# A change to a kernel

A Trainium2 kernel in Tile for eight cores. Each change is traced through the code before it is run; then its result is given, and at the end why.

## The inputs

From the reference program:

~~~python
kernel_name = 'mk_conv_seq_d2_conv_nchw512_f4ee38'
~~~

The reference program's inputs, by name, type and shape, before any split over the cores:

~~~text
x: bfloat16 [8, 512, 32, 32]
L0_conv_gn_weight: bfloat16 [512]
L0_conv_gn_bias: bfloat16 [512]
L0_conv_w_qkv: bfloat16 [1536, 512]
L0_conv_b_qkv: bfloat16 [1536]
L0_conv_w_proj: bfloat16 [512, 512]
L0_conv_b_proj: bfloat16 [512]
L1_conv_gamma: bfloat16 [512]
L1_conv_beta: bfloat16 [512]
L1_conv_q_w: bfloat16 [512, 512]
L1_conv_q_b: bfloat16 [512]
L1_conv_k_w: bfloat16 [512, 512]
L1_conv_k_b: bfloat16 [512]
L1_conv_v_w: bfloat16 [512, 512]
L1_conv_v_b: bfloat16 [512]
L1_conv_p_w: bfloat16 [512, 512]
L1_conv_p_b: bfloat16 [512]
~~~

## The kernel

This version passes the check below.

~~~python
from collections import deque
from contextlib import ExitStack
from concourse import bass, mybir
from concourse.libnrt import PhysicalAddress, logical_to_physical_core_id
from concourse.kernels.custom_comms.operand import get_peer_info
ET = mybir.EngineType
AF = mybir.ActivationFunctionType
OP = mybir.AluOpType
BF = mybir.dt.bfloat16
F32 = mybir.dt.float32
I32 = mybir.dt.int32
T = 1024
C = 512
LIM_LO = 2.0 ** -40
LIM_HI = 2.0 ** 40
def input_shard_spec():
    eight = ("core_a", "core_b", "hbm")
    return {"x": (eight, None, None, None), "L0_conv_w_proj": (eight, None), "L1_conv_k_w": (None, eight), "L1_conv_p_w": (eight, None)}
def make_identity(nc, t):
    nc.gpsimd.memset(t, 1.0)
    nc.gpsimd.affine_select(out=t, in_=t, pattern=[[-1, 128]], compare_op=OP.is_equal, fill=0.0, base=0, channel_multiplier=1)
def make_blocks(nc, t, size, value):
    n = 128 // size
    v = t.rearrange("p (g i) -> p g i", i=size)
    nc.gpsimd.memset(t, value)
    nc.gpsimd.affine_select(out=v, in_=v, pattern=[[-size, n], [0, size]], compare_op=OP.is_ge, fill=0.0, base=0, channel_multiplier=1)
    nc.gpsimd.affine_select(out=v, in_=v, pattern=[[size, n], [0, size]], compare_op=OP.is_ge, fill=0.0, base=size - 1, channel_multiplier=-1)
def kernel(tc, ins, outs):
    nc = tc.nc
    out = outs[0]
    ov = out.rearrange("b (ct p) h w -> p b ct (h w)", p=128)
    x_d = ins["x"].rearrange("b (ct p) h w -> p (b ct) (h w)", p=128)
    CH = 256
    NCH = T // CH
    with ExitStack() as es:
        const = es.enter_context(tc.tile_pool(name="const", bufs=1))
        work = es.enter_context(tc.tile_pool(name="work", bufs=1))
        pp = es.enter_context(tc.tile_pool(name="pp", bufs=4))
        pc = es.enter_context(tc.tile_pool(name="pc", bufs=2))
        small = es.enter_context(tc.tile_pool(name="small", bufs=4))
        psS = es.enter_context(tc.tile_pool(name="psS", bufs=3, space=bass.MemoryType.PSUM))
        psM = es.enter_context(tc.tile_pool(name="psM", bufs=2, space=bass.MemoryType.PSUM))
        es.enter_context(tc.manual_schedule(engines={ET.PE, ET.DVE, ET.Activation}))
        x = work.tile([128, 4, T], BF, name="x")
        for ct in range(4):
            (nc.sync if ct % 2 == 0 else nc.scalar).dma_start(out=x[:, ct], in_=x_d[:, ct])
        bq = ins["L0_conv_b_qkv"].rearrange("(hp h2 three j) -> three hp h2 j", h2=2, three=3, j=64)
        GW, GB, BQ, BP, GAM, BET, QB, VB2, PB, BV = range(10)
        names = {GW: "L0_conv_gn_weight", GB: "L0_conv_gn_bias", BP: "L0_conv_b_proj", GAM: "L1_conv_gamma", BET: "L1_conv_beta",
                 QB: "L1_conv_q_b", VB2: "L1_conv_v_b", PB: "L1_conv_p_b"}
        rows_a = const.tile([12, 128], BF, name="rows_a")
        rows_b = const.tile([28, 128], BF, name="rows_b")
        def load_vec(eng, i):
            dst = rows_a[4 * i:4 * i + 4, :] if i < 3 else rows_b[4 * i - 12:4 * i - 8, :]
            if i in names:
                eng.dma_start(out=dst, in_=ins[names[i]].rearrange("(a b) -> a b", b=128))
            else:
                eng.dma_start(out=dst.rearrange("a (h2 j) -> a h2 j", h2=2), in_=bq[0 if i == BQ else 2])
        load_vec(nc.sync, GW)
        load_vec(nc.sync, GB)
        load_vec(nc.sync, BQ)
        wr = work.tile([128, 4, C], BF, name="wr")
        nc.sync.dma_start(out=wr[:], in_=ins["L0_conv_w_qkv"].rearrange("(h x) c -> x h c", x=192)[0:128, 0:4])
        own = work.tile([128, C], BF, name="own")
        ownp = work.tile([64, C], BF, name="ownp")
        pid = nc.sync.partition_id()
        wown = ins["L0_conv_w_qkv"]
        nc.sync.dma_start(out=own[0:64], in_=wown[bass.ds(pid * 192 + 128, 64), :])
        nc.sync.dma_start(out=own[64:128], in_=wown[bass.ds((pid // 2) * 192 + (pid % 2) * 64 + 768, 64), :])
        nc.sync.dma_start(out=ownp[:], in_=ins["L0_conv_w_proj"][:, :])
        warm = const.tile([128, 512], BF, name="warm")
        nc.vector.memset(warm[:], 0.0)
        warmx = const.tile([128, 1], F32, name="warmx")
        nc.scalar.activation(warmx[:], warm[:, 0:1], AF.Exp)
        ident = const.tile([128, 128], BF, name="ident")
        make_identity(nc, ident[:])
        m16 = const.tile([128, 128], F32, name="m16")
        make_blocks(nc, m16[:], 16, 1.0 / 16)
        mhalf = const.tile([128, 4], F32, name="mhalf")
        nc.gpsimd.memset(mhalf[:], -0.5)
        m64 = const.tile([128, 128], F32, name="m64")
        make_blocks(nc, m64[:], 64, 1.0 / 64 / T)
        ones = const.tile([128, 128], BF, name="ones")
        nc.gpsimd.memset(ones[:], 1.0)
        mine = const.tile([128, 640], BF, name="mine")
        nc.gpsimd.memset(mine[:, 512:640], 0.0)
        vt = [work.tile([128, 8, 65], BF, name=f"vt{i}") for i in range(8)]
        for sb in range(8):
            nc.gpsimd.memset(vt[sb][:, :, 64:65], 1.0)
        def spin(n):
            ps = psS.tile([128, 512], F32, tag="S", name="spin")
            for i in range(n):
                nc.tensor.matmul(ps[:], lhsT=warm[:, 0:128], rhs=warm[:], start=True, stop=True)
        mine_a = work.tile([128, 4, 192], BF, name="mine_a", tag="r_L1_conv_q_w")
        every_a = work.tile([128, 8, 4 * 192], BF, name="every_a")
        ea = every_a[:].rearrange("p r (ct i) -> p r ct i", i=192)
        wT = [work.tile([128, 4, C], BF, name=f"wT{k}") for k in range(2)]
        wpT = work.tile([128, 4, C], BF, name="wpT")
        def flip_w(hp):
            ps = psS.tile([128, 2, 4, 128], BF, tag="S", name="tps")
            for e in range(2):
                for ct in range(4):
                    nc.tensor.transpose(ps[:, e, ct], wr[:, 2 * hp + e, ct * 128:(ct + 1) * 128], ident[:])
            def evac():
                for k in range(2):
                    nc.scalar.copy(wT[k][:, :, hp * 128:hp * 128 + 128].rearrange("p ct (e j) -> p e ct j", e=2), ps[:, :, :, 64 * k:64 * k + 64])
            return evac
        def flip_own():
            ps = psS.tile([128, 4, 192], BF, tag="S", name="ops")
            for ct in range(4):
                nc.tensor.transpose(ps[:, ct, 0:128], own[:, ct * 128:(ct + 1) * 128], ident[:])
                nc.tensor.transpose(ps[:, ct, 128:192], ownp[:, ct * 128:(ct + 1) * 128], ident[:64, :64])
            nc.scalar.copy(mine_a[:], ps[:])
        def gather_a():
            with tc.collective(replica_groups=[list(range(8))], shared_outs=[every_a[:]], sems=1) as cg:
                cg.remote_dma_broadcast_einops(every_a[:], mine_a[:].rearrange("p a b -> p (a b)"), remote_sem=cg.sems[0], repeat="R p f -> S p R f")
                cg.wait_inc(cg.sems[0], 16, acquire=[every_a[:]])
            for k in range(2):
                nc.gpsimd.tensor_copy(wT[k][:, :, 256:512].rearrange("p ct (h i) -> p ct h i", h=4),
                                      ea.rearrange("p (h k) ct i -> p k ct h i", k=2)[:, k, :, :, 64:128])
            nc.gpsimd.tensor_copy(wpT[:].rearrange("p ct (r i) -> p ct r i", r=8), ea[:, :, :, 128:192].rearrange("p r ct i -> p ct r i"))
        def affine(st, w, b):
            g = psM.tile([128, 4, 2], F32, tag="m", name="gps")
            gf = g[:].rearrange("p a b -> p (a b)")
            nc.tensor.matmul(gf, lhsT=m16[:], rhs=st[:].rearrange("p a b -> p (a b)"), start=True, stop=True)
            nc.tensor.transpose(vps[:], rows_a[:], ident[:12, :12])
            var = small.tile([128, 4], F32, name="var")
            gs = small.tile([128, 4, 2], F32, name="gs")
            nc.vector.tensor_copy(gs[:], g[:])
            nc.vector.tensor_tensor(var[:], gs[:, :, 0], gs[:, :, 0], OP.mult)
            nc.vector.tensor_tensor(var[:], gs[:, :, 1], var[:], OP.subtract)
            rs = small.tile([128, 4], F32, name="rs")
            nc.vector.tensor_scalar(var[:], in0=var[:], scalar1=0.0, scalar2=1e-5, op0=OP.max, op1=OP.add)
            nc.gpsimd.tensor_tensor(rs[:], var[:], mhalf[:, 0:4], OP.pow)
            late()
            flip_own()
            spin(4)
            nc.vector.tensor_copy(va[:].rearrange("p a b -> p (a b)"), vps[:])
            a = small.tile([128, 4], F32, name="a_g1")
            d = small.tile([128, 4], F32, name="d_g1")
            mw = small.tile([128, 4], F32, name="mw")
            nc.vector.tensor_tensor(mw[:], gs[:, :, 0], w, OP.mult)
            nc.vector.tensor_tensor(a[:], rs[:], w, OP.mult)
            nc.vector.tensor_tensor(d[:], rs[:], mw[:], OP.mult)
            nc.vector.tensor_tensor(d[:], b, d[:], OP.subtract)
            return a, d
        st1 = const.tile([128, 4, 2], F32, name="st1")
        junk = work.tile([128, T], BF, name="junk")
        va = const.tile([128, 3, 4], F32, name="va")
        vps = psM.tile([128, 12], BF, tag="m", name="vps")
        nc.scalar.activation(junk[:], x[:, 1], AF.Identity, scale=1.0 / T, accum_out=st1[:, 1, 0:1])
        nc.scalar.activation(junk[:], x[:, 1], AF.Square, scale=1.0 / 32, accum_out=st1[:, 1, 1:2])
        half3 = small.tile([128, 2], F32, name="half3")
        nc.scalar.activation(junk[:, 0:512], x[:, 3, 0:512], AF.Identity, scale=1.0 / T, accum_out=half3[:, 0:1])
        nc.scalar.activation(junk[:, 0:512], x[:, 3, 0:512], AF.Square, scale=1.0 / 32, accum_out=half3[:, 1:2])
        bs = {ct: small.tile([128, 2, 6], F32, name=f"bs{ct}") for ct in (0, 2, 3)}
        ag = {ct: small.tile([128, 2], F32, name=f"ag{ct}") for ct in (0, 2, 3)}
        m2 = small.tile([128, 1], F32, name="m2")
        def bn(ct, k):
            nc.vector.bn_stats(bs[ct][:, k], x[:, ct, k * 512:(k + 1) * 512])
        def agg(ct):
            nc.vector.bn_aggr(ag[ct][:], bs[ct][:].rearrange("p a b -> p (a b)"))
        def moments(ct):
            nc.vector.tensor_copy(st1[:, ct, 0:1], ag[ct][:, 0:1])
            nc.vector.scalar_tensor_tensor(st1[:, ct, 1:2], in0=ag[ct][:, 0:1], scalar=ag[ct][:, 0:1], in1=ag[ct][:, 1:2], op0=OP.mult, op1=OP.add)
        bn(0, 0)
        bn(0, 1)
        bn(2, 0)
        agg(0)
        bn(2, 1)
        moments(0)
        nc.vector.bn_stats(bs[3][:, 0], x[:, 3, 512:1024])
        agg(2)
        nc.vector.bn_aggr(ag[3][:], bs[3][:, 0])
        moments(2)
        nc.vector.scalar_tensor_tensor(m2[:], in0=ag[3][:, 0:1], scalar=ag[3][:, 0:1], in1=ag[3][:, 1:2], op0=OP.mult, op1=OP.add)
        nc.vector.scalar_tensor_tensor(st1[:, 3, 0:1], in0=ag[3][:, 0:1], scalar=0.5, in1=half3[:, 0:1], op0=OP.mult, op1=OP.add)
        nc.vector.scalar_tensor_tensor(st1[:, 3, 1:2], in0=m2[:], scalar=0.5, in1=half3[:, 1:2], op0=OP.mult, op1=OP.add)
        spin(12)
        flip_w(0)()
        late = flip_w(1)
        a1, d1 = affine(st1, va[:, GW], va[:, GB])
        gather_a()
        wks = work.tile([128, 4, 64], BF, name="wks")
        wps = work.tile([64, C], BF, name="wps")
        def load_w(name):
            t = work.tile([128, 4, C], BF, name="r_" + name)
            nc.sync.dma_start(out=t[:], in_=ins[name].rearrange("(ot p) c -> p ot c", p=128))
            return t
        for i in (BET, GAM, QB, VB2, BV, BP, PB):
            load_vec(nc.sync, i)
        w_qr = load_w("L1_conv_q_w")
        nc.sync.dma_start(out=wks[:], in_=ins["L1_conv_k_w"].rearrange("(ot p) c -> p ot c", p=128))
        nc.sync.dma_start(out=wps[:], in_=ins["L1_conv_p_w"][:, :])
        w_vr = load_w("L1_conv_v_w")
        h = work.tile([128, 4, T], BF, name="h")
        for th in range(2):
            cols = slice(th * 512, (th + 1) * 512)
            for ct in range(3):
                nc.vector.tensor_scalar(h[:, ct, cols], in0=x[:, ct, cols], scalar1=a1[:, ct:ct + 1], scalar2=d1[:, ct:ct + 1], op0=OP.mult, op1=OP.add)
            nc.scalar.activation(h[:, 3, cols], x[:, 3, cols], AF.Identity, scale=a1[:, 3:4], bias=d1[:, 3:4])
        q = [work.tile([128, T], BF, name=f"q{i}") for i in range(4)]
        k_ = [work.tile([128, T], BF, name=f"k{i}") for i in range(4)]
        aT = work.tile([128, 8, C], BF, name="aT")
        a_ = work.tile([128, 4, T], BF, name="a_")
        rall = const.tile([128, 72], F32, name="rall")
        rl0 = rall[:, 0:64].rearrange("p (a b) -> p a b", b=4)
        rl1 = rall[:, 64:72].rearrange("p (a b) -> p a b", b=2)
        def g_qk(hp, w, th):
            dst = (q if w == 0 else k_)[hp]
            ps = psM.tile([128, 512], F32, tag="m", name="qps")
            for ct in range(4):
                nc.tensor.matmul(ps[:], lhsT=wT[w][:, ct, hp * 128:(hp + 1) * 128], rhs=h[:, ct, th * 512:(th + 1) * 512], start=ct == 0, stop=ct == 3)
                if ct < 3:
                    yield
            if w == 1 and hp == 0:
                nc.scalar.copy(dst[:, th * 512:(th + 1) * 512], ps[:])
            elif w == 1:
                nc.vector.tensor_copy(dst[:, th * 512:(th + 1) * 512], ps[:])
            else:
                nc.vector.tensor_scalar(dst[:, th * 512:(th + 1) * 512], in0=ps[:], scalar1=va[:, BQ, hp:hp + 1], scalar2=None, op0=OP.add)
        def g_v(sb):
            ps = psM.tile([128, 512], F32, tag="m", name="vps2")
            for ct in range(4):
                nc.tensor.matmul(ps[:], lhsT=h[:, ct, sb * 128:(sb + 1) * 128], rhs=ea[:, :, ct, 0:64], start=ct == 0, stop=ct == 3)
                if ct < 3:
                    yield
            nc.vector.tensor_copy(vt[sb][:, :, 0:64], ps[:].rearrange("p (a b) -> p a b", b=64))
        def score(g):
            hp, th, sb = g // 16, g % 16 // 8, g % 8
            if g % 8 == 0:
                P[hp, th] = pp.tile([128, 2, 8, 512], BF, tag="P", name="P")
            S = psS.tile([128, 2, 512], F32, tag="S", name="S")
            for e in range(2):
                nc.tensor.matmul(S[:, e], lhsT=k_[hp][64 * e:64 * e + 64, sb * 128:(sb + 1) * 128],
                                 rhs=q[hp][64 * e:64 * e + 64, th * 512:(th + 1) * 512], start=True, stop=True)
            nc.scalar.activation(P[hp, th][:, :, sb], S[:], AF.Exp, scale=0.125)
        def g_av(hp, e, half):
            head = 2 * hp + e
            ps = psM.tile([128, 4, 65], F32, tag="m", name="avps")
            for i in range(4):
                for sb in range(8):
                    nc.tensor.matmul(ps[:, i], lhsT=P[hp, half][:, e, sb, i * 128:(i + 1) * 128], rhs=vt[sb][:, head], start=sb == 0, stop=sb == 7)
                if i < 3:
                    yield
            r = rl0[:, 2 * head + half]
            nc.vector.reciprocal(r, ps[:, :, 64])
            nc.vector.tensor_tensor(aT[:, half * 4:half * 4 + 4, head * 64:head * 64 + 64], ps[:, :, 0:64],
                                    r.unsqueeze(2).broadcast_to([128, 4, 64]), OP.mult)
        P = {}
        qk_half = lambda *a: list(g_qk(*a))
        v_proj = lambda *a: list(g_v(*a))
        attend = lambda *a: list(g_av(*a))
        def flip(hp, half, act=False):
            tp = psM.tile([128, 512], BF, tag="m", name="atp")
            for i in range(4):
                nc.tensor.transpose(tp[:, i * 128:(i + 1) * 128], aT[:, half * 4 + i, hp * 128:(hp + 1) * 128], ident[:])
            (nc.scalar.copy if act else nc.vector.tensor_copy)(a_[:, hp, half * 512:(half + 1) * 512], tp[:])
        every = work.tile([128, 8, 640], BF, name="every")
        M_t = work.tile([128, 4, C], BF, name="M", tag="wr")
        M = [M_t[:, 0:2], M_t[:, 2:4]]
        brow = const.tile([1, 2, C], BF, name="brow")
        vec = const.tile([128, 7, 4], F32, name="vec")
        vecb = const.tile([128, 7, 4], BF, name="vecb")
        raw = const.tile([128, 2, 4, 64], BF, name="raw")
        wpsT = const.tile([128, 4, 64], BF, name="wpsT")
        def vectors():
            ps = psM.tile([128, 28], BF, tag="m", name="vps2")
            nc.tensor.transpose(ps[:], rows_b[:], ident[:28, :28])
            nc.vector.tensor_copy(vec[:].rearrange("p a b -> p (a b)"), ps[:])
            nc.vector.tensor_copy(vecb[:].rearrange("p a b -> p (a b)"), ps[:])
        def col(i):
            return vec[:, i - 3]
        def colb(i, ct):
            return vecb[:, i - 3, ct:ct + 1]
        def flip_p():
            ps = psM.tile([128, 4, 64], BF, tag="m", name="pps")
            for mt in range(4):
                nc.tensor.transpose(ps[:, mt], wps[:, mt * 128:(mt + 1) * 128], ident[:64, :64])
            nc.vector.tensor_copy(wpsT[:], ps[:])
        def g_fold(i, l, r):
            ps = psM.tile([128, 4, 64], F32, tag="m", name="fps")
            for cb in range(4):
                for ot in range(4):
                    nc.tensor.matmul(ps[:, cb], lhsT=l[:, ot, cb * 128:(cb + 1) * 128], rhs=r[:, ot], start=ot == 0, stop=ot == 3)
                if cb % 2 == 0:
                    yield
            nc.vector.tensor_copy(raw[:, i], ps[:])
            nc.vector.tensor_tensor(mine[:, 256 * i:256 * i + 256].rearrange("p (a b) -> p a b", b=64), ps[:],
                                    col(GAM).unsqueeze(2).broadcast_to([128, 4, 64]), OP.mult)
        def fold_bias():
            ps = psM.tile([1, 2, 64], F32, tag="m", name="rps")
            for i, (b, w) in enumerate(((QB, wks), (VB2, wpsT))):
                for ct in range(4):
                    nc.tensor.matmul(ps[:, i], lhsT=colb(b, ct), rhs=w[:, ct], start=ct == 0, stop=False)
                for ct in range(4):
                    nc.tensor.matmul(ps[:, i], lhsT=colb(BET, ct), rhs=raw[:, i, ct], start=False, stop=ct == 3)
            nc.vector.tensor_copy(mine[0:1, 512:640], ps[:].rearrange("p a b -> p (a b)"))
        def gather():
            with tc.collective(replica_groups=[list(range(8))], shared_outs=[every[:]], sems=1) as cg:
                cg.remote_dma_broadcast_einops(every[:], mine[:], remote_sem=cg.sems[0], repeat="R p f -> S p R f")
                cg.wait_inc(cg.sems[0], 16, acquire=[every[:]])
        b0 = const.tile([128, 4], F32, name="b0")
        b1 = const.tile([128, 4], F32, name="b1")
        ub = const.tile([128, 4], F32, name="ub")
        def carried():
            ps = psM.tile([128, 4], F32, tag="m", name="bps")
            for ob in range(4):
                for ct in range(4):
                    nc.tensor.matmul(ps[:, ob:ob + 1], lhsT=wpT[:, ct, ob * 128:(ob + 1) * 128], rhs=colb(BV, ct), start=ct == 0, stop=ct == 3)
            nc.vector.tensor_tensor(b0[:], ps[:], col(BP), OP.add)
        def spread():
            for i in range(2):
                nc.gpsimd.tensor_copy(M[i][:].rearrange("p ct (r i) -> p r ct i", i=64), every[:, :, 128 * i:128 * i + 128].rearrange("p r (ct i) -> p r ct i", i=64))
            nc.gpsimd.tensor_copy(brow[:].rearrange("p b (r i) -> p r b i", i=64), every[0:1, :, 512:640].rearrange("p r (b i) -> p r b i", i=64))
        def gathered_bias():
            ps = psM.tile([128, 2, 4], F32, tag="m", name="gbps")
            for i in range(2):
                for cb in range(4):
                    nc.tensor.matmul(ps[:, i, cb:cb + 1], lhsT=brow[:, i, cb * 128:(cb + 1) * 128], rhs=ones[0:1, 0:1], start=True, stop=True)
            nc.vector.tensor_tensor(ub[:], ps[:, 0], col(GAM), OP.mult)
            nc.vector.tensor_tensor(b1[:], ps[:, 1], col(PB), OP.add)
        for w in range(2):
            qk_half(0, w, 0)
        qk_half(0, 1, 1)
        qk = lambda *a: ("b", lambda: g_qk(*a))
        vp = lambda sb: ("b", lambda: g_v(sb))
        av = lambda *a: ("b", lambda: g_av(*a))
        fl = lambda hp, half: ("s", lambda: flip(hp, half))
        def publish():
            fold_bias()
            gather()
            spread()
        order = deque([
            qk(0, 0, 1), vp(0), vp(1), vp(2), vp(3), vp(4), qk(1, 0, 0), qk(1, 1, 0), vp(5), qk(1, 1, 1), vp(6), vp(7), qk(1, 0, 1),
            av(0, 0, 0), av(0, 1, 0), qk(2, 0, 0), qk(2, 1, 0), av(0, 0, 1), fl(0, 0), av(0, 1, 1), qk(2, 1, 1),
            av(1, 0, 0), fl(0, 1), ("s", vectors), qk(2, 0, 1), av(1, 1, 0), av(1, 0, 1), fl(1, 0), qk(3, 0, 0), ("s", flip_p), qk(3, 1, 0), av(1, 1, 1), ("f", lambda: g_fold(0, w_qr, wks)), qk(3, 1, 1),
            av(2, 0, 0), fl(1, 1), qk(3, 0, 1), ("f", lambda: g_fold(1, w_vr, wpsT)), av(2, 1, 0), av(2, 0, 1), fl(2, 0), ("s", publish), av(2, 1, 1), fl(2, 1),
            av(3, 0, 0), av(3, 1, 0), ("s", carried)])
        smalls, folds, state = deque(), deque(), dict(now=None, done=0, fresh=True)
        def step():
            while state["now"] is None:
                if not order:
                    return False
                kind, f = order.popleft()
                if kind == "s":
                    smalls.append(f)
                elif kind == "f":
                    folds.append(f)
                else:
                    state.update(now=f(), done=0)
            if next(state["now"], 0) is None:
                state["done"] += 1
            else:
                state.update(now=None, fresh=False)
            return True
        quota, spent = 0.0, 0
        total = sum({"b": 4, "f": 2, "s": 0}[kind] for kind, _ in order)
        for g0 in range(0, 64, 3):
            for g in range(g0, min(g0 + 3, 64)):
                score(g)
                quota += 70 / 30 if g < 30 else (total - 70) / 34
            state["fresh"] = True
            if folds and (state["now"] is None or state["done"] <= 1):
                list(folds.popleft()())
                spent += 2
            while spent < quota and step():
                spent += 1
                if smalls and state["now"] is not None and state["fresh"] and state["done"] <= 1:
                    smalls.popleft()()
            if smalls and (state["now"] is None or state["done"] == 3):
                smalls.popleft()()
        while step() or smalls or folds:
            while folds:
                list(folds.popleft()())
            while smalls:
                smalls.popleft()()
        x1 = work.tile([128, 4, T], BF, name="x1")
        xb = work.tile([128, 4, T], BF, name="xb", tag="x")
        h2 = work.tile([128, 4, T], BF, name="h2", tag="h")
        u = work.tile([128, 4, T], BF, name="u", tag="aT")
        sAB = const.tile([128, 4, 2, 2], F32, name="sAB")
        pr = {}
        added = {(1, 1), (2, 1), (3, 1)}
        def proj(ob, th, cts, addx=False):
            if (ob, th) not in pr:
                if (ob, th) == (1, 1):
                    pr[ob, th] = psM.tile([128, 512], F32, tag="m", name="pps")[:]
                elif th:
                    pr[ob, th] = psS.tile([128, 512], F32, tag="S", name="pps")[:]
                else:
                    both = psS.tile([128, 2, 512], F32, tag="S", name="pps")
                    pr[ob, th], pr[ob + 1, th] = both[:, 0], both[:, 1]
            cols = slice(th * 512, (th + 1) * 512)
            if addx:
                nc.tensor.matmul(pr[ob, th], lhsT=ident[:], rhs=x[:, ob, cols], start=True, stop=False)
            for ct in cts:
                nc.tensor.matmul(pr[ob, th], lhsT=wpT[:, ct, ob * 128:(ob + 1) * 128], rhs=a_[:, ct, cols], start=ct == 0 and (ob, th) not in added, stop=ct == 3)
        def finish0(ob, th, mode=0):
            cols = slice(th * 512, (th + 1) * 512)
            sa, sb = sAB[:, ob, th, 0:1], sAB[:, ob, th, 1:2]
            if mode == 2:
                nc.scalar.activation(x1[:, ob, cols], pr[ob, th], AF.Identity, bias=b0[:, ob:ob + 1], accum_out=sa)
                nc.scalar.activation(junk[:, cols], pr[ob, th], AF.Square, bias=b0[:, ob:ob + 1], accum_out=sb)
                return
            nc.vector.scalar_tensor_tensor(x1[:, ob, cols], in0=pr[ob, th], scalar=b0[:, ob:ob + 1], in1=x[:, ob, cols], op0=OP.add, op1=OP.add, accum_out=sa)
            if mode == 1:
                nc.vector.scalar_tensor_tensor(junk[:, 0:512], in0=x1[:, ob, cols], scalar=1.0, in1=x1[:, ob, cols], op0=OP.mult, op1=OP.mult, accum_out=sb)
            else:
                nc.scalar.activation(junk[:, cols], x1[:, ob, cols], AF.Square, accum_out=sb)
        rs2 = {}
        def stats2(o):
            g = psM.tile([128, 2, 2, 2], F32, tag="m", name="gps2")
            nc.tensor.matmul(g[:].rearrange("p a b c -> p (a b c)"), lhsT=m64[:], rhs=sAB[:, o:o + 2].rearrange("p a b c -> p (a b c)"), start=True, stop=True)
            gs = small.tile([128, 2, 2], F32, name="gs2")
            nc.vector.tensor_reduce(gs[:], g[:].rearrange("p a b c -> p a c b"), axis=mybir.AxisListType.X, op=OP.add)
            var = small.tile([128, 2], F32, name="var2")
            nc.vector.tensor_tensor(var[:], gs[:, :, 0], gs[:, :, 0], OP.mult)
            nc.vector.tensor_tensor(var[:], gs[:, :, 1], var[:], OP.subtract)
            rs = small.tile([128, 2], F32, name="rs2")
            nc.vector.tensor_scalar(var[:], in0=var[:], scalar1=0.0, scalar2=1e-5, op0=OP.max, op1=OP.add)
            nc.gpsimd.tensor_tensor(rs[:], var[:], mhalf[:, 0:2], OP.pow)
            for i in range(2):
                rs2[o + i] = gs[:, i, 0:1], rs[:, i:i + 1]
        def apply2(ob):
            m, rs = rs2[ob]
            for th in range(2):
                cols = slice(th * 512, (th + 1) * 512)
                nc.vector.tensor_scalar(h2[:, ob, cols], in0=x1[:, ob, cols], scalar1=m, scalar2=rs, op0=OP.subtract, op1=OP.mult)
        for ob in range(2):
            proj(ob, 0, (0, 1, 2))
        flip(3, 0)
        attend(3, 0, 1)
        proj(0, 0, (3,))
        proj(1, 0, (3,))
        finish0(0, 0)
        finish0(1, 0)
        attend(3, 1, 1)
        proj(2, 0, (0, 1, 2, 3))
        proj(3, 0, (0, 1, 2, 3))
        flip(3, 1, act=True)
        finish0(2, 0)
        finish0(3, 0)
        proj(0, 1, (0, 1, 2))
        proj(1, 1, (0,), addx=True)
        proj(0, 1, (3,))
        proj(1, 1, (1, 2, 3))
        finish0(0, 1, 1)
        finish0(1, 1, 2)
        proj(2, 1, (0, 1, 2, 3), addx=True)
        stats2(0)
        finish0(2, 1, 2)
        proj(3, 1, (0, 1, 2, 3), addx=True)
        finish0(3, 1, 2)
        gathered_bias()
        spin(2)
        apply2(0)
        apply2(1)
        ut = {}
        def u_part(cb, th, cts):
            if (cb, th) not in ut:
                if cb < 3:
                    if (cb, 0) not in ut:
                        both = psS.tile([128, T], F32, tag="S", name="ups")
                        ut[cb, 0], ut[cb, 1] = both[:, 0:512], both[:, 512:1024]
                else:
                    ut[cb, th] = psM.tile([128, 512], F32, tag="m", name="ups2")[:]
            for ct in cts:
                nc.tensor.matmul(ut[cb, th], lhsT=M[ct // 2][:, ct % 2, cb * 128:(cb + 1) * 128], rhs=h2[:, ct, th * 512:(th + 1) * 512], start=ct == 0, stop=ct == 3)
        def u_all(cbs, cts):
            for cb in cbs:
                for th in range(2):
                    u_part(cb, th, cts)
        def u_out(cb, th, eng):
            cols = slice(th * 512, (th + 1) * 512)
            if eng == 0:
                nc.scalar.activation(u[:, cb, cols], ut[cb, th], AF.Identity, bias=ub[:, cb:cb + 1], scale=col(GAM)[:, cb:cb + 1])
            else:
                nc.vector.tensor_scalar(u[:, cb, cols], in0=ut[cb, th], scalar1=col(GAM)[:, cb:cb + 1], scalar2=ub[:, cb:cb + 1], op0=OP.mult, op1=OP.add)
        u_all((0, 1, 2), (0,))
        stats2(2)
        u_all((0, 1, 2), (1,))
        apply2(2)
        u_all((3,), (0, 1))
        apply2(3)
        u_all((0, 1, 2, 3), (2,))
        for cb in (3, 0, 1, 2):
            for th in range(2):
                u_part(cb, th, (3,))
            for th in range(2):
                u_out(cb, th, th)
        vn = [work.tile([128, C], BF, name=f"vn{i}", tag=f"vt{i}") for i in range(8)]
        def vn_proj(sb):
            ps = psM.tile([128, 512], F32, tag="m", name="nps")
            for ct in range(4):
                nc.tensor.matmul(ps[:], lhsT=h2[:, ct, sb * 128:(sb + 1) * 128], rhs=every[:, :, 256 + ct * 64:320 + ct * 64], start=ct == 0, stop=ct == 3)
            if sb % 2:
                nc.vector.tensor_copy(vn[sb][:], ps[:])
            else:
                nc.scalar.copy(vn[sb][:], ps[:])
        scale2 = float(C) ** -0.5
        grp = T // CH
        def scores1(ci, Pc, sg):
            S = psS.tile([128, grp, CH], F32, tag="S", name="S1")
            for i in range(grp):
                sb = sg * grp + i
                for ct in range(4):
                    nc.tensor.matmul(S[:, i], lhsT=h2[:, ct, sb * 128:(sb + 1) * 128], rhs=u[:, ct, ci * CH:(ci + 1) * CH], start=ct == 0, stop=ct == 3)
            nc.scalar.activation(Pc[:, sg * grp:(sg + 1) * grp], S[:], AF.Exp, scale=scale2)
        recv = [pp.tile([128, 8, 4, CH], BF, tag="P", name="recv") for _ in range(NCH)]
        flag = const.tile([1, 8], I32, name="flag")
        flags = const.tile([1, 8, 8], I32, name="flags")
        nc.gpsimd.memset(flag[:], 0)
        ccs = ExitStack()
        cc = ccs.enter_context(tc.collective(replica_groups=[list(range(8))], shared_outs=[r[:] for r in recv] + [flags[:]], sems=2 * NCH + 4))
        ys = [work.tile([128, 4, CH], BF, name=f"y{ci}", tag=f"q{ci}") for ci in range(NCH)]
        def send(ci):
            cols = slice(ci * CH, (ci + 1) * CH)
            rv = recv[ci]
            y = ys[ci]
            last = ci + 1 == NCH
            groups = [(ob, ob + 1) for ob in range(4)] if last else [(0, 2), (2, 3), (3, 4)] if ci + 2 == NCH else [(0, 2), (2, 4)]
            s0 = 2 * ci + last
            for arm in tc.SwitchCoreId([ET.Pool, ET.SP], n=128):
                rank = arm.logical % 8
                PA = lambda l: PhysicalAddress.from_phys(logical_to_physical_core_id(l, arm.node_id_4), node_id=arm.node_id_4)
                dst = PA(arm.logical - rank)
                if rank:
                    p = get_peer_info(arm.pa, dst)
                    for i, (o0, o1) in enumerate(groups):
                        cc.remote_dma(rv[:, rank, o0:o1], y[:, o0:o1], remote_sem=cc.sems[s0 + i], pid=p.peer_pid, routing_id=p.peer_routing_id, dma_engine_mask=p.peer_dma_mask)
                else:
                    if ci == 0:
                        cc.wait_entry_barrier(synchronizes=[])
                    tot = sum(get_peer_info(PA(arm.logical + j), dst).peer_dma_mask.bit_count() for j in range(1, 8))
                    for i, (o0, o1) in enumerate(groups):
                        for a, b in ([[(0, 1), (1, 2), (2, 3)], [], [(3, 4)], []][i] if last else [(o0, o1)]):
                            nc.sync.dma_start(out=ov[:, 0, a:b, cols], in_=y[:, a:b])
                        cc.wait_inc(cc.sems[s0 + i], tot, acquire=[rv[:, :, o0:o1]])
                        for ob in range(o0, o1):
                            nc.sync.dma_start(out=ov[:, 1:8, ob, cols], in_=rv[:, 1:8, ob])
        part = {}
        def presum(ci):
            part[ci] = small.tile([128, CH], BF, name="part", bufs=2)
            with nc.allow_low_precision(reason="four terms, summed in fp32 by the engine, rounded once like the bf16 terms themselves"):
                nc.vector.tensor_reduce(part[ci][:], Pc[ci][:, 0:grp].rearrange("p s t -> p t s"), axis=mybir.AxisListType.X, op=OP.add)
        def rowsum1(ci):
            lp = psS.tile([128, 2], F32, tag="S", name="lps")
            first = grp - 1 if ci in part else 0
            for i in range(2):
                t = slice(i * 128, (i + 1) * 128)
                for sb in range(first, 8):
                    nc.tensor.matmul(lp[:, i:i + 1], lhsT=part[ci][:, t] if ci in part and sb < grp else Pc[ci][:, sb, t], rhs=ones[:, 0:1], start=sb == first, stop=sb == 7)
            r = rl1[:, ci]
            nc.vector.reciprocal(r, lp[:])
            dg = small.tile([128, 2, 128], BF, name="dg", bufs=2)
            for i in range(2):
                nc.vector.tensor_scalar(dg[:, i], in0=ident[:], scalar1=r[:, i:i + 1], scalar2=None, op0=OP.mult)
            return dg
        def spread1(dg):
            ps = psS.tile([128, CH], F32, tag="S", name="rbps")
            nc.tensor.matmul(ps[:], lhsT=ones[:], rhs=dg[:].rearrange("p a b -> p (a b)"), start=True, stop=True)
            rl = small.tile([128, CH], F32, name="rl", bufs=2)
            nc.scalar.copy(rl[:], ps[:])
            return rl
        def raise_flag():
            hi = small.tile([128, 1], F32, name="hi")
            nc.vector.tensor_reduce(hi[:], rall[:], axis=mybir.AxisListType.X, op=OP.max)
            lo = small.tile([128, 1], F32, name="lo")
            nc.vector.tensor_reduce(lo[:], rall[:], axis=mybir.AxisListType.X, op=OP.min)
            ok = small.tile([128, 1], F32, name="ok")
            nc.vector.tensor_scalar(ok[:], in0=lo[:], scalar1=LIM_LO, scalar2=None, op0=OP.is_ge)
            nc.vector.scalar_tensor_tensor(ok[:], in0=hi[:], scalar=LIM_HI, in1=ok[:], op0=OP.is_le, op1=OP.mult)
            bad = small.tile([128, 1], BF, name="bad")
            nc.vector.tensor_scalar(bad[:], in0=ok[:], scalar1=-1.0, scalar2=1.0, op0=OP.mult, op1=OP.add)
            return bad
        def send_flag(bad):
            ps = psS.tile([1, 1], F32, tag="S", name="badps")
            nc.tensor.matmul(ps[:], lhsT=bad[:], rhs=ones[:, 0:1], start=True, stop=True)
            nc.vector.tensor_copy(flag[:, 0:1], ps[:])
        def attend1(ci, Pc, rl, ob, mid=None):
            ps = psM.tile([128, CH], F32, tag="m", name="ops")
            for sb in range(8):
                nc.tensor.matmul(ps[:], lhsT=vn[sb][:, ob * 128:(ob + 1) * 128], rhs=Pc[:, sb], start=sb == 0, stop=sb == 7)
            if mid is not None:
                rl = spread1(mid)
            tmp = small.tile([128, CH], BF, name="tmp")
            nc.vector.tensor_tensor(tmp[:], ps[:], rl[:], OP.mult)
            nc.vector.tensor_tensor(ys[ci][:, ob], tmp[:], xb[:, ob, ci * CH:(ci + 1) * CH], OP.add)
            return rl
        Pc = [pc.tile([128, 8, CH], BF, tag="Pc", name="Pc")]
        for sb in range(4):
            vn_proj(sb)
        scores1(0, Pc[0], 0)
        scores1(0, Pc[0], 1)
        vn_proj(4)
        vn_proj(5)
        dg = rowsum1(0)
        vn_proj(6)
        vn_proj(7)
        rl = spread1(dg)
        for ob in range(4):
            nc.vector.tensor_scalar(xb[:, ob], in0=x1[:, ob], scalar1=b1[:, ob:ob + 1], scalar2=None, op0=OP.add)
        for ci in range(NCH):
            left = NCH - 1 - ci
            if left:
                Pc.append(pc.tile([128, 8, CH], BF, tag="Pc", name="Pc"))
            rl = attend1(ci, Pc[ci], rl, 0, None if left else dg)
            if left > 1:
                scores1(ci + 1, Pc[ci + 1], 0)
            attend1(ci, Pc[ci], rl, 1)
            if left > 1:
                presum(ci + 1)
            if left > 1:
                scores1(ci + 1, Pc[ci + 1], 1)
            elif left:
                scores1(ci + 1, Pc[ci + 1], 0)
            else:
                send_flag(bad)
            attend1(ci, Pc[ci], rl, 2)
            if left > 1:
                dg = rowsum1(ci + 1)
            elif left:
                presum(ci + 1)
                scores1(ci + 1, Pc[ci + 1], 1)
            attend1(ci, Pc[ci], rl, 3)
            if left > 1:
                rl = spread1(dg)
            elif left:
                dg = rowsum1(ci + 1)
                bad = raise_flag()
            send(ci)
        cc.remote_dma_broadcast_einops(flags[:], flag[:], remote_sem=cc.sems[2 * NCH + 3], repeat="R p f -> S p R f")
        cc.wait_inc(cc.sems[2 * NCH + 3], 16, acquire=[flags[:]])
        ccs.close()
        anybad = const.tile([1, 1], I32, name="anybad")
        nc.vector.tensor_reduce(anybad[:], flags[:].rearrange("p a b -> p (a b)"), axis=mybir.AxisListType.X, op=OP.max)
        def softmax_rows(S, scale):
            Sf = S[:].rearrange("p a b -> p (a b)")
            nm = small.tile([128, 1], F32, name="nm")
            nc.vector.tensor_reduce(nm[:], Sf, axis=mybir.AxisListType.X, op=OP.max)
            nc.vector.tensor_scalar(nm[:], in0=nm[:], scalar1=-scale, scalar2=None, op0=OP.mult)
            Pn = pc.tile([128, 8, 128], BF, tag="Pc", name="Pn")
            l = small.tile([128, 1], F32, name="lrow")
            nc.scalar.activation(Pn[:].rearrange("p a b -> p (a b)"), Sf, AF.Exp, scale=scale, bias=nm[:], accum_out=l[:])
            nc.vector.reciprocal(l[:], l[:])
            nc.vector.tensor_scalar(Pn[:], in0=Pn[:], scalar1=l[:], scalar2=None, op0=OP.mult)
            tp = psM.tile([128, 8, 128], BF, tag="m", name="ptp")
            for sb in range(8):
                nc.tensor.transpose(tp[:, sb], Pn[:, sb], ident[:])
            PT = pc.tile([128, 8, 128], BF, tag="Pc", name="PT")
            nc.vector.tensor_copy(PT[:], tp[:])
            return PT
        v = nc.values_load(anybad[0:1, 0:1], min_val=0, max_val=128)
        with tc.If(v > 0):
            x = work.tile([128, 4, T], BF, name="x", tag="x")
            h = work.tile([128, 4, T], BF, name="h", tag="h")
            for ct in range(4):
                nc.sync.dma_start(out=x[:, ct], in_=x_d[:, ct])
                nc.vector.tensor_scalar(h[:, ct], in0=x[:, ct], scalar1=a1[:, ct:ct + 1], scalar2=d1[:, ct:ct + 1], op0=OP.mult, op1=OP.add)
            q = [work.tile([128, T], BF, name=f"q{i}", tag=f"q{i}") for i in range(4)]
            k_ = [work.tile([128, T], BF, name=f"k{i}", tag=f"k{i}") for i in range(4)]
            vt = [work.tile([128, 8, 65], BF, name=f"vt{i}", tag=f"vt{i}") for i in range(8)]
            aT = work.tile([128, 8, C], BF, name="aT", tag="aT")
            for hp in range(4):
                for w in range(2):
                    for th in range(2):
                        qk_half(hp, w, th)
            for sb in range(8):
                v_proj(sb)
            for hp in range(4):
                for tb in range(8):
                    for e in range(2):
                        S = psS.tile([128, 2, 512], F32, tag="S", name="Sf")
                        for th in range(2):
                            nc.tensor.matmul(S[:, th], lhsT=q[hp][64 * e:64 * e + 64, tb * 128:(tb + 1) * 128],
                                             rhs=k_[hp][64 * e:64 * e + 64, th * 512:(th + 1) * 512], start=True, stop=True)
                        PT = softmax_rows(S, 0.125)
                        ps = psM.tile([128, 64], F32, tag="m", name="afps")
                        head = 2 * hp + e
                        for sb in range(8):
                            nc.tensor.matmul(ps[:], lhsT=PT[:, sb], rhs=vt[sb][:, head, 0:64], start=sb == 0, stop=sb == 7)
                        nc.vector.tensor_copy(aT[:, tb, head * 64:head * 64 + 64], ps[:])
                for half in range(2):
                    flip(hp, half)
            pr.clear()
            added.clear()
            for th in range(2):
                for ob in range(4):
                    proj(ob, th, (0, 1, 2, 3))
                    finish0(ob, th)
            h2 = work.tile([128, 4, T], BF, name="h2", tag="h")
            u = work.tile([128, 4, T], BF, name="u", tag="aT")
            xb = work.tile([128, 4, T], BF, name="xb", tag="x")
            vn = [work.tile([128, C], BF, name=f"vn{i}", tag=f"vt{i}") for i in range(8)]
            for o in (0, 2):
                stats2(o)
                for ob in (o, o + 1):
                    apply2(ob)
                    nc.vector.tensor_scalar(xb[:, ob], in0=x1[:, ob], scalar1=b1[:, ob:ob + 1], scalar2=None, op0=OP.add)
            ut.clear()
            for cb in range(4):
                for th in range(2):
                    u_part(cb, th, (0, 1, 2, 3))
                for th in range(2):
                    u_out(cb, th, th)
            for sb in range(8):
                vn_proj(sb)
            yf = [work.tile([128, 2, 4, 256], BF, name=f"yf{half}", tag=("r_L1_conv_q_w", "r_L1_conv_v_w")[half]) for half in range(2)]
            for tb in range(8):
                S = psS.tile([128, 2, 512], F32, tag="S", name="Sf")
                for th in range(2):
                    for ct in range(4):
                        nc.tensor.matmul(S[:, th], lhsT=u[:, ct, tb * 128:(tb + 1) * 128], rhs=h2[:, ct, th * 512:(th + 1) * 512], start=ct == 0, stop=ct == 3)
                PT = softmax_rows(S, scale2)
                for ob in range(4):
                    ps = psM.tile([128, 128], F32, tag="m", name="ofps")
                    for sb in range(8):
                        nc.tensor.matmul(ps[:], lhsT=vn[sb][:, ob * 128:(ob + 1) * 128], rhs=PT[:, sb], start=sb == 0, stop=sb == 7)
                    nc.vector.tensor_tensor(yf[tb // 4][:, tb % 4 // 2, ob, tb % 2 * 128:tb % 2 * 128 + 128], ps[:], xb[:, ob, tb * 128:(tb + 1) * 128], OP.add)
            rf = [pp.tile([128, 8, 4, 256], BF, tag="P", name="rf") for _ in range(4)]
            with tc.collective(replica_groups=[list(range(8))], shared_outs=[r[:] for r in rf], sems=4) as cf:
                for i in range(4):
                    cf.remote_dma_broadcast_einops(rf[i][:].rearrange("p r a b -> p r (a b)"), yf[i // 2][:, i % 2].rearrange("p a b -> p (a b)"),
                                                   remote_sem=cf.sems[i], repeat="R p f -> S p R f")
                for i in range(4):
                    cf.wait_inc(cf.sems[i], 16, acquire=[rf[i][:]])
            for i in range(4):
                for ob in range(4):
                    nc.sync.dma_start(out=ov[:, :, ob, i * 256:(i + 1) * 256], in_=rf[i][:, :, ob])
~~~

## The check

Each version is built for the chip and then run in the instruction-level simulator with its race detector on. The run must end, and the outputs must be finite and agree with the reference within bounds. A version can fail by a data race, a semaphore race, a deadlock, NaN or inf, wrong values, a read of memory that it has not written, or a refusal by the build. The simulator fills memory that was never written with NaN and refuses most reads of bytes that still belong to an earlier tile. Tile gives a tile its slot at its first write; tiles of one tag take their slots in the order in which the code first writes them, while other ready work may be reordered; a deadlock over slots is found when the kernel is built.

## Change 1, to the kernel above

~~~diff
--- before.py
+++ after.py
@@ -333,8 +333,8 @@
             spread()
         order = deque([
             qk(0, 0, 1), vp(0), vp(1), vp(2), vp(3), vp(4), qk(1, 0, 0), qk(1, 1, 0), vp(5), qk(1, 1, 1), vp(6), vp(7), qk(1, 0, 1),
-            av(0, 0, 0), av(0, 1, 0), qk(2, 0, 0), qk(2, 1, 0), av(0, 0, 1), fl(0, 0), av(0, 1, 1), qk(2, 1, 1),
-            av(1, 0, 0), fl(0, 1), ("s", vectors), qk(2, 0, 1), av(1, 1, 0), av(1, 0, 1), fl(1, 0), qk(3, 0, 0), ("s", flip_p), qk(3, 1, 0), av(1, 1, 1), ("f", lambda: g_fold(0, w_qr, wks)), qk(3, 1, 1),
+            av(0, 0, 0), av(0, 1, 0), ("s", vectors), qk(2, 0, 0), ("s", flip_p), qk(2, 1, 0), av(0, 0, 1), fl(0, 0), av(0, 1, 1), qk(2, 1, 1),
+            av(1, 0, 0), fl(0, 1), qk(2, 0, 1), av(1, 1, 0), av(1, 0, 1), fl(1, 0), qk(3, 0, 0), qk(3, 1, 0), av(1, 1, 1), ("f", lambda: g_fold(0, w_qr, wks)), qk(3, 1, 1),
             av(2, 0, 0), fl(1, 1), qk(3, 0, 1), ("f", lambda: g_fold(1, w_vr, wpsT)), av(2, 1, 0), av(2, 0, 1), fl(2, 0), ("s", publish), av(2, 1, 1), fl(2, 1),
             av(3, 0, 0), av(3, 1, 0), ("s", carried)])
         smalls, folds, state = deque(), deque(), dict(now=None, done=0, fresh=True)
@@ -361,14 +361,17 @@
                 score(g)
                 quota += 70 / 30 if g < 30 else (total - 70) / 34
             state["fresh"] = True
+            quiet = False
             if folds and (state["now"] is None or state["done"] <= 1):
                 list(folds.popleft()())
                 spent += 2
+                state["fresh"] = False
+                quiet = True
             while spent < quota and step():
                 spent += 1
                 if smalls and state["now"] is not None and state["fresh"] and state["done"] <= 1:
                     smalls.popleft()()
-            if smalls and (state["now"] is None or state["done"] == 3):
+            if smalls and not quiet and (state["now"] is None or state["done"] == 3):
                 smalls.popleft()()
         while step() or smalls or folds:
             while folds:
@@ -578,12 +581,10 @@
             ps = psS.tile([1, 1], F32, tag="S", name="badps")
             nc.tensor.matmul(ps[:], lhsT=bad[:], rhs=ones[:, 0:1], start=True, stop=True)
             nc.vector.tensor_copy(flag[:, 0:1], ps[:])
-        def attend1(ci, Pc, rl, ob, mid=None):
+        def attend1(ci, Pc, rl, ob):
             ps = psM.tile([128, CH], F32, tag="m", name="ops")
             for sb in range(8):
                 nc.tensor.matmul(ps[:], lhsT=vn[sb][:, ob * 128:(ob + 1) * 128], rhs=Pc[:, sb], start=sb == 0, stop=sb == 7)
-            if mid is not None:
-                rl = spread1(mid)
             tmp = small.tile([128, CH], BF, name="tmp")
             nc.vector.tensor_tensor(tmp[:], ps[:], rl[:], OP.mult)
             nc.vector.tensor_tensor(ys[ci][:, ob], tmp[:], xb[:, ob, ci * CH:(ci + 1) * CH], OP.add)
@@ -605,29 +606,24 @@
             left = NCH - 1 - ci
             if left:
                 Pc.append(pc.tile([128, 8, CH], BF, tag="Pc", name="Pc"))
-            rl = attend1(ci, Pc[ci], rl, 0, None if left else dg)
+            rl = attend1(ci, Pc[ci], rl, 0)
             if left > 1:
                 scores1(ci + 1, Pc[ci + 1], 0)
             attend1(ci, Pc[ci], rl, 1)
-            if left > 1:
+            if left == 1:
+                scores1(ci + 1, Pc[ci + 1], 0)
+            if left:
                 presum(ci + 1)
-            if left > 1:
                 scores1(ci + 1, Pc[ci + 1], 1)
-            elif left:
-                scores1(ci + 1, Pc[ci + 1], 0)
             else:
                 send_flag(bad)
             attend1(ci, Pc[ci], rl, 2)
-            if left > 1:
+            if left:
                 dg = rowsum1(ci + 1)
-            elif left:
-                presum(ci + 1)
-                scores1(ci + 1, Pc[ci + 1], 1)
             attend1(ci, Pc[ci], rl, 3)
-            if left > 1:
+            if left:
                 rl = spread1(dg)
-            elif left:
-                dg = rowsum1(ci + 1)
+            if left == 1:
                 bad = raise_flag()
             send(ci)
         cc.remote_dma_broadcast_einops(flags[:], flag[:], remote_sem=cc.sems[2 * NCH + 3], repeat="R p f -> S p R f")
~~~

### Trace

1. Hunks in order.
 - `order`: `("s", vectors)` moves before `qk(2, 0, 0)` and `("s", flip_p)` before `qk(2, 1, 0)`. This touches `vec`, `vecb`, `wpsT` and psM tag "m".
 - Pacing loop: new `quiet`. After a fold, `fresh` becomes False and the trailing small is suppressed for that group. This touches when `flip`, `publish` and `carried` run.
 - `attend1`: `mid` goes.
 - Tail loop: for `left == 1`, `presum`, both `scores1`, `rowsum1` and `spread1` run in ci=2. This touches tags "S", "Pc", "part", "dg", "rl".

2. Pacing arithmetic. There are 13+7+8+5+2 = 35 "b" items at 4 steps each, plus two folds at 2, so `total` = 144. The quota rises 7 per group up to g=29, then 2.176 per score. Item n takes steps 4n-3 to 4n before the folds. The order of "b" and "f" items is unchanged and `fresh`/`quiet` never gate `step()`, so `spent`, projections and P-tile releases stay where they were. Only smalls move.

3. Do `vectors` and `flip_p` run before their readers? `vectors` enters the queue at step 61 (item 16). The group g=24..26 ends near 64 (63 if rounding differs), with `now` None or `done` 3, so it pops there. `flip_p` enters at step 65 and pops right after it or at a later group's end. Fold 0 reads `col(GAM)` and fold 1 reads `wpsT`, so the fold times are needed.

4. Folds and later groups:
 - `fl(0,0)` enters at 73 and pops at spent 84 (item 21 ended).
 - `fl(0,1)` enters at 85 and pops there (`done` 1, fresh).
 - `fl(1,0)` enters at 97 and pops at 103.
 - Fold 0 enters at 109. The g=48 group starts with `done` 2, so it waits; it runs at g=51 with `now` None, giving spent 118.
 - Steps 119..123 then queue `fl(1,1)` and fold 1. `fresh = False` holds smalls back.
 - Fold 1 runs at g=54 with `av(2,1,0)` at `done` 1, giving spent 125; the group ends at 129, again quiet.

 Both preparations are long done, so these reads are covered.

5. Can `publish` overtake fold 1, or be lost? It is queued at step 133 with `fl(2,0)`, after fold 1 at 125. At 136 `fl(1,1)` pops. At 137 `fl(2,1)` is queued and `fl(2,0)` pops. The g=60 group ends at 142 with `done` 2. At g=63 spent reaches 144 with `now` None, so `publish` pops. The final `while step() or smalls or folds` moves `carried` into `smalls`, gets False from `step()`, and drains `fl(2,1)` and `carried`. Thus `mine[:, 0:512]`, `raw` and `wpsT` precede `fold_bias` and the gather, and `proj(ob, 0, (0, 1, 2))` follows every flip with hp below 3. `gathered_bias()` and `u_all` follow `spread()` in code, so the lateness costs time only.

6. Does each flip see finished `aT`? `flip(2,0)` needs `av(2,0,0)` and `av(2,1,0)`; both end by step 128, and it pops at 137. `flip(2,1)` drains after `av(2,1,1)` ended at 136. `flip(1,1)` at 136 is well after `av(1,1,1)`. The delay does not overwrite anything, since every `aT` head/half region is written once here.

7. psM has two slots. Could a small find both held for ever? At a pop, at most one generator tile is open (`qps`, `vps2` or `avps`). The small writes and evacuates its own tile before the next PE instruction in code. For fold 1, `avps` holds one slot and `fps` the other; the fold finishes with its two DVE reads, and the next allocation comes later. Suppressing a small after a fold removes allocations rather than adding them. Each open tile has its own bank, so the small's start flag clears nothing in it. No cycle forms.

8. Is the input of the earlier `flip_p` ready without a wait loop? In code `wps` is loaded on the sync queue behind `w_qr`, whose tag `r_L1_conv_q_w` was `mine_a`'s, and `w_qr`'s load waits for `gather_a`'s send. That send depends on `flip_own`, issued in `affine` before all of this. PE has already read `every_a` in `vp(0)`, so it was already past the gather. `rows_b` is loaded ahead of `w_qr`. Nothing in that chain waits for `flip_p`. Its operands are a [64,128] bf16 slice and `ident[:64, :64]`, into a bf16 PSUM tile; unchanged.

9. Tail, by trip. ci=0 (left 3) and ci=1 (left 2) keep the old sequence: attend 0, scores 0, attend 1, presum, scores 1, attend 2, rowsum, attend 3, spread. ci=2 (left 1) is: attend 0, attend 1, `scores1(3,·,0)`, `presum(3)`, `scores1(3,·,1)`, attend 2, `dg = rowsum1(3)`, attend 3, `rl = spread1(dg)`, `raise_flag`, send. ci=3 is: attend 0, attend 1, `send_flag(bad)`, attend 2, attend 3.

10. Names and contents. `presum(3)` reads `Pc[3][:, 0:4]`, all written by `scores1(…, 0)` with `grp` = 4. `rowsum1(3)` starts at `sb` = 3 with `part[3]`, then takes 4..7 after the second `scores1`. Each row sum has one start and one stop, columns in sequence. `rl` in ci=3 is the one from `spread1` at ci=2; `attend1` returns it unchanged. `raise_flag` follows `rowsum1(3)`, so all 72 `rall` columns are written: 64 by `g_av`, 8 by four row sums.

11. Slots. `Pc[3]` takes `Pc[1]`'s slot, whose readers ended in ci=1. "rl" has two: the fourth takes that of chunk 1, whose last use was attend 3 of ci=1, while chunk 2's stays live. "dg" and "part" likewise need only the second-last released. Tag "S" has three slots; S1, S1, lps, rbps, badps each have their reader emitted before another wraps round. Banks: 3×2 + 2 = 8, unchanged. No caller still passes `mid`; the only calls are in this loop.

12. Is there a new cross-engine cycle? `rbps` is copied by `nc.scalar.copy` after the exps of chunk 3 on ACT; its matmul needs `dg`, from DVE after the `lps` reciprocal. DVE order is attend 2, reciprocal, dg, attend 3, flag; PE order is attend 2, lps, attend 3, rbps. Both agree. The send of `ys[2]` comes after its four blocks as before, with semaphore numbering and totals untouched.

13. Weighing. The riskiest new dependence is the delayed `publish` and flips against their readers. It is closed by the g=63 trailing pop and the drain loop before the first `proj`. Next is `rl` crossing from ci=2 to ci=3, closed by `if left: rl = spread1(dg)`. No fault was found; the forecast is a pass, with residual risk in unprinted collective and scheduler behaviour.

Verdict before the run: it passes the check (chance of passing: 91 in 100).

### Result

The version passed the check.

## Why change 1 passed

A near version read memory that it had not written, or went out of bounds:

~~~text
concourse.bass_interp.WorkerFailure: Worker process crashed during simulation: 1 (exit code 1), 2 (exit code 1), 3 (exit code 1), 4 (exit code 1), 5 (exit code 1), 6 (exit code 1), 7 (exit code 1), 8 (exit code 1)
Worker 1 raised RuntimeError: Attempt to read data for sbuf tensor wpsT_327 (id: 72) accessed memory that's uninitialized
(The other workers' errors are in this exception's `raised`, and on stderr.)
~~~

From that version to this one (the hunks that bear on the fault; 2 others are left out):

~~~diff
--- before.py
+++ after.py
@@ -334,6 +334,6 @@
         order = deque([
             qk(0, 0, 1), vp(0), vp(1), vp(2), vp(3), vp(4), qk(1, 0, 0), qk(1, 1, 0), vp(5), qk(1, 1, 1), vp(6), vp(7), qk(1, 0, 1),
-            av(0, 0, 0), av(0, 1, 0), qk(2, 0, 0), qk(2, 1, 0), av(0, 0, 1), fl(0, 0), av(0, 1, 1), qk(2, 1, 1),
-            av(1, 0, 0), fl(0, 1), ("s", vectors), qk(2, 0, 1), av(1, 1, 0), av(1, 0, 1), fl(1, 0), qk(3, 0, 0), ("s", flip_p), qk(3, 1, 0), av(1, 1, 1), ("f", lambda: g_fold(0, w_qr, wks)), qk(3, 1, 1),
+            av(0, 0, 0), av(0, 1, 0), ("s", vectors), qk(2, 0, 0), ("s", flip_p), qk(2, 1, 0), av(0, 0, 1), fl(0, 0), av(0, 1, 1), qk(2, 1, 1),
+            av(1, 0, 0), fl(0, 1), qk(2, 0, 1), av(1, 1, 0), av(1, 0, 1), fl(1, 0), qk(3, 0, 0), qk(3, 1, 0), av(1, 1, 1), ("f", lambda: g_fold(0, w_qr, wks)), qk(3, 1, 1),
             av(2, 0, 0), fl(1, 1), qk(3, 0, 1), ("f", lambda: g_fold(1, w_vr, wpsT)), av(2, 1, 0), av(2, 0, 1), fl(2, 0), ("s", publish), av(2, 1, 1), fl(2, 1),
             av(3, 0, 0), av(3, 1, 0), ("s", carried)])
~~~

The weak place is `flip_p` before fold 1. `g_fold(1, w_vr, wpsT)` reads `wpsT`, only `flip_p` writes it, and it must come first in the trace. The code alone decides this: `quiet` and `fresh = False` hold smalls back in a group that runs a fold, and smalls leave first-in, first-out.

The near version has those pacing lines with the old `order`. There `flip_p` is queued at step 101, behind `vectors` and `fl(1, 0)`. `vectors` pops at spent 103 and `fl(1, 0)` at 116. At g=51 fold 0 runs and blocks every pop. At g=54 fold 1 runs first and its matmul reads `wpsT` unwritten. The message names `wpsT` as "uninitialized"; the schedule is recounted from the code.

In the kernel before the change, with the same old order, `fresh` stays True after fold 0, so step 119 (`done` 1) pops `flip_p` before fold 1.

Here `("s", flip_p)` stands before `qk(2, 1, 0)`. It is queued at step 65 and popped by 84 on either rounding of the quota, while fold 1 waits until spent reaches 123. `vectors`, also moved, precedes fold 0's `col(GAM)`.

On a chip. No chip run of this version is shown, and a pass in the simulator leaves that open.

The trace in hindsight. The forecast was right. Steps 3 and 4 decided it: `vectors` pops at the end of the g=24..26 group, `flip_p` soon after, fold 0 at g=51 and fold 1 at g=54, each matching a recount of `quota` and `spent`. Step 13 ranks the delayed `publish` as the main risk, whereas the near version broke at `flip_p` before fold 1, which the trace had closed earlier without asking what the new gating does to the old order. The result settles, for the simulator, the doubts on delayed flips, on `rl` passing from ci=2 to ci=3, and on the slots. The residual doubt was over unprinted collective and scheduler behaviour.

To carry over. When a pacing rule changes so that deferred items are held back around other work, replay the queue with numbers and check that each deferred writer still pops before the item that reads its buffer.
